# A change to a kernel

A Trainium2 kernel in raw Bass. Each change is traced through the code before it is run; then its result is given, and at the end why.

## The inputs

From the reference program:

~~~python
kernel_name = 'mk_seq_preln_d1_jaxref_r4_8b9ab8'
~~~

The reference program's inputs, by name, type and shape:

~~~text
L0_attn_x: float32 [2, 1024, 512]
L0_attn_Wq: float32 [512, 64]
L0_attn_Wk: float32 [512, 64]
L0_attn_Wv: float32 [512, 128]
L0_attn_Wo: float32 [128, 512]
L0_attn_Wb: float32 [512, 64]
L0_attn_bb: float32 [64]
L0_attn_Wd: float32 [512, 64]
L0_attn_bd: float32 [64]
L0_ffn_w1: float32 [1408, 512]
L0_ffn_w2: float32 [1408, 512]
L0_ffn_w3: float32 [512, 1408]
~~~

## The kernel

This version passes the check below. Parts that the changes do not touch are left out, as marked.

~~~python
import concourse.bass as bass
from concourse import mybir
from contextlib import ExitStack
class Steps:
    def __init__(self):
        self.n = 0
    def next(self):
        self.n += 1
        return self.n
def build_gated_delta_ternary_ffn(nc, x, Wq, Wk, Wv, Wo, Wb, bb, Wd, bd, w1, w2, w3, out):
    f32, f16, u32 = mybir.dt.float32, mybir.dt.float16, mybir.dt.uint32
    ALU, ACT, AX = mybir.AluOpType, mybir.ActivationFunctionType, mybir.AxisListType
    B, T, D = x.shape
    K, V, H = Wq.shape[1], Wv.shape[1], w1.shape[0]
    P = 128
    C = T // P
    DT, HT = D // P, H // P
    G = C // 2
    NL = 7
    FRONT = C - 2
    LN_EPS, Q_EPS = 1e-5, 1e-8
    WN = HT * D
    QU = 4
    SL = WN // QU
    XS = 2048.0
    HS = 64.0
    ROUND = 1.5 * 2.0 ** 23
    QS = 3
# ... lines 29 to 34 left out
    with ctx:
        def sb(name, shape, dt=f32):
            return ctx.enter_context(nc.sbuf_tensor(name, shape, dt))
        def pb(name, dt=f32, n=512):
            return ctx.enter_context(nc.psum_tensor(name, [P, n], dt))
        def sem(name):
            return ctx.enter_context(nc.semaphore(name))
        x_sb = sb("x_sb", [P, B, C, D])
        XT = DT * 512
        w_nat = sb("w_nat", [P, 3 * WN + XT])
        nat = [w_nat[:, at:at + WN] for at in (0, WN + XT, 2 * WN + XT)]
        w12T, w3T = sb("w12T", [P, 2 * DT, H], f16), sb("w3T", [P, HT, D], f16)
# ... lines 47 to 52 left out
        X = sb("X", [P, NL, 2 * P])
# ... lines 54 to 66 left out
        ident16 = ident[:, :].bitcast(f16)
        ones = sb("ones", [P, P])
        mask = sb("mask", [P, NL, P // 2])
        sc = sb("sc", [P, B, P])
        abs_part = sb("abs_part", [P, 3, QU])
        abs_sum = sb("abs_sum", [P, 3])
        gamma, inv = sb("gamma", [P, 3]), sb("inv", [P, 3])
        unround = sb("unround", [P, 1])
        q12 = sb("q12", [P, QS, 2, D], f16)
        spare = xn[:, 0, :, :].rearrange("p b d -> p (b d)").bitcast(f16).rearrange("p (s d) -> p s d", d=D)
        q3 = spare[:, 0:QS, :]
        GT = sb("GT", [P, P])
        S = sb("S", [P, V])
        oT = sb("oT", [P, B, P])
        hid = w_nat[:, 0:WN].bitcast(f16).rearrange("p (j s n) -> p s j n", s=2, j=HT)
        xT = w_nat[:, WN:WN + G * XT].bitcast(f16).rearrange("p (g s t n) -> p g s t n", g=G, s=2, t=DT)
        gap = w_nat[:, WN:WN + XT]
        abs_out = [w12T[:, DT * k:DT * k + DT, 2 * P:2 * P + SL // DT] for k in range(2)]
        abs3_out = [w3T[:, HT - 6 + 3 * k:HT - 3 + 3 * k, :].rearrange("p a n -> p (a n)")[:, 0:SL].rearrange(
            "p (t n) -> p t n", t=DT) for k in range(2)]
        xnT_tail = gap.rearrange("p (a t b n) -> p a t b n", a=2, t=DT, b=B)
        late = xnT[:, :, :, :, :].rearrange("p a t b n -> p (a t b n)")
        sig = late[:, 0:2 * 512].rearrange("p (s n) -> p s n", s=2)
        hid32 = late[:, 2 * 512:4 * 512].rearrange("p (s n) -> p s n", s=2)
        X_odd = w12T[:, :, H - 4 * P:H].bitcast(f32)
        class Scratch:
            def __init__(self, flat):
                self.zkd, self.sp = (
                    flat[:, 2 * n * P:2 * (n + 1) * P].rearrange("p (a n) -> p a n", a=2) for n in range(2))
                self.e_b, self.e_d, self.z_abs, self.z_pos, self.z_ln, self.u_1 = (
                    flat[:, n * P:(n + 1) * P] for n in range(4, 10))
        w3T_flat = w3T[:, :, :].rearrange("p a n -> p (a n)").bitcast(f32)
        scratch_front = [Scratch(w3T_flat[:, (HT - 6) * D // 2:HT * D // 2]),
                         Scratch(w3T_flat[:, 0:10 * P])]
        scratch_tail = [Scratch(nat[2][:, (2 + 3 * k) * D:(5 + 3 * k) * D]) for k in range(2)]
        bank = [pb(f"ffn{n}") for n in range(3)]
        lev, oc, pd = pb("lev", n=1024), pb("oc", n=1024), pb("pd")
        pab = [lev[:, b * 512:(b + 1) * 512] for b in range(B)]
# ... lines 105 to 109 left out
        bias_in = sem("bias_in")
# ... lines 111 to 113 left out
        stats_ready, rstd_ready = sem("stats_ready"), sem("rstd_ready")
        xn0_ready, xn1_ready = sem("xn0_ready"), sem("xn1_ready")
        tile_T = sem("tile_T")
        xnT0_ready, xnT1_ready = sem("xnT0_ready"), sem("xnT1_ready")
        proj_done, v_done, v_stored = sem("proj_done"), sem("v_done"), sem("v_stored")
        z_copied, z_ready, beta_ready, u_ready = (sem("z_copied"), sem("z_ready"), sem("beta_ready"),
                                                  sem("u_ready"))
        stored = sem("stored")
        abs_done, abs_summed, sums_spread = sem("abs_done"), sem("abs_summed"), sem("sums_spread")
        ABS12, ABS3 = slice(0, 2), slice(2, 3)
        ABS_ACT = (3, 4, 5, 6, 7, 8, 9, 12)
        rounded12, rounded3 = sem("rounded12"), sem("rounded3")
        quantised12, quantised3 = sem("quantised12"), sem("quantised3")
        w12_in = [sem(f"w12_in{n}") for n in range(QS)]
        w3_in = [sem(f"w3_in{n}") for n in range(QS)]
        factors_ready, chain_ready, levels_done = sem("factors_ready"), sem("chain_ready"), sem("levels_done")
        scores_ready, gt_ready, o_done = sem("scores_ready"), sem("gt_ready"), sem("o_done")
        state_ready, oT_ready, attn_done = sem("state_ready"), sem("oT_ready"), sem("attn_done")
        stats2_ready, rstd2_ready, xn2_ready = sem("stats2_ready"), sem("rstd2_ready"), sem("xn2_ready")
        xhi_ready, xlo0_ready, xlo1_ready, xT_in = (sem("xhi_ready"), sem("xlo0_ready"), sem("xlo1_ready"),
# ... lines 134 to 138 left out
        def kept(c, a, b):
            return store[:, c, a * P:b * P]
        def FG(c, l):
            if l == 0:
                return kept(c, 1, 3)
            return X_odd[:, l - 1, :] if c == 1 else X[:, l - 1, :]
        def F(c, l):
            return FG(c, l)[:, 0:P]
        def Gk(c, l):
            return FG(c, l)[:, P:2 * P]
        def query_beta(c):
            return store[:, c, :].rearrange("p (a n) -> p a n", n=P)[:, 0:4:3, :]
        def half(b):
            return slice(b * K, (b + 1) * K)
        def second(ap, l):
            return ap.rearrange("p (n two h) -> p n two h", two=2, h=2 ** l)[:, :, 1, :]
        def level(ap, l):
            return ap.rearrange("p (n h) -> p n h", h=2 ** l)
# ... lines 157 to 159 left out
        def tot_of(c, l):
            return tot[:, c % 2, off[l - 1]:off[l]]
        def factors(c, l):
            n = P // 2 ** (l + 1)
            at = 2 * (2 * P - P // 2 ** l * 2)
            return tmk[:, c % 2, at:at + 4 * n]
        def scratch(c):
            return scratch_front[c % 2] if c < FRONT else scratch_tail[c - FRONT]
        def turned(c):
            return (xnT if c < FRONT else xnT_tail)[:, c % 2, :, :, :]
        def t_bank(c, b):
            return bank[b] if c < FRONT else pd
        def z_bank(c):
            return bank[2] if c < FRONT else pd
        def wo_bank(c, b):
            return bank[b] if c == 0 else pab[b]
        def sums_at(which):
            return pd[:, which] if which is ABS3 else bank[0][:, which]
        UNITS = HT + DT
        PE_AFTER = {"levels": (2, 8), "o": (4, 10), "wo": (5, 11)}
        DVE_AFTER = {"chain0": (0, 6), "chain1": (1, 7), "masks": (2, 8), "state": (4, 10),
                     "norm2": (5, 11), "apply": (6, 12), "xlo": (7, 13)}
        ACT_AFTER = {"gt": (2, 8), "oT": (4, 10), "xhi": (7, 13)}
        POOL_AFTER = {"fetch": (0, 3), "norm2": (6, 12), "xlo": (7, 13)}
        TAIL_G = 1
        PE_TAIL = {"turn0": (5, 9), "turn1": (6, 10), "z": (7, 11), "v": (8, 12)}
        ACT_TAIL = {"norm0": (4, 5), "turned0": (6, 10), "zcopy": (8, 12), "exps": (11, 12)}
        DVE_TAIL = {"mean_var": (2, 3), "norm1": (4, 5), "turned1": (6, 10), "gates": (12, 13),
                    "vcopy": (8, 12)}
        W12_FRONT = 5
        W12_AT = {0: (5,), 1: (6, 7), 2: (8, 9), 3: (10,)}
        W3_AT = {5: (0, 1), 6: (2, 3), 7: (4, 5), 8: (6, 7), 9: (8, 9), 10: (10,)}
        R12_AT = {0: (5, 6), 1: (7, 8), 2: (9, 10)}
        R3_AT = {3: (0, 1), 4: (2, 3), 5: (4, 5), 6: (6, 7)}
        R3_CUT = (0, 5 * P, H)
        def stages(after, u):
            return [(s, k) for s in after for k in range(2) if after[s][k] == u]
        def tile(c, b):
            return x_sb[:, b, c, :]
        def xT_tile(c, b):
            at = 2 * (c % 2) + b
            return xT[:, c // 2, :, :, at * P:(at + 1) * P].rearrange("p s t n -> p (s t) n")
        def tiles(ap):
            return ap.rearrange("p (t n) -> p t n", t=DT)
        carried = Steps()
        def carry_wait():
            n = carried.next()
            nc.vector.memset(idle[:, n - 1:n], 0.0)
        block = ctx.enter_context(nc.Block())
        @block.sync
        def _(sp_):
            def load_x(c):
                for b in range(B):
                    sp_.dma_start(x_sb[:, b, c, :], x_v[:, b, c, :]).then_inc(x_in[c], 16)
            def load_w(n, h):
                if n < 2:
                    at = slice(0, 6) if h == 0 else slice(6, HT)
                    sp_.dma_start(nat[n].rearrange("p (j c) -> p j c", j=HT)[:, at, :], wn_v[n][:, at, :]
                                  ).then_inc(w_in[n][h], 16)
                else:
                    at = slice(2 * h, 2 * h + 2)
                    sp_.dma_start(nat[2].rearrange("p (t r) -> p t r", t=DT)[:, at, :], w3_v[:, at, :]
                                  ).then_inc(w_in[n][h], 16)
            load_x(0)
            for dst, w in ((wqk[:, :, 0:K], Wq), (wqk[:, :, K:2 * K], Wk), (wbd[:, :, 0:K], Wb),
                           (wbd[:, :, K:2 * K], Wd)):
                sp_.dma_start(dst, w.rearrange("(t p) k -> p t k", p=P)).then_inc(weights_in, 16)
            load_x(1)
            load_x(2)
            sp_.dma_start(wv[:, :, :], Wv.rearrange("(t p) k -> p t k", p=P)).then_inc(wv_in, 16)
            load_w(0, 0)
            for b in range(B):
                rows = slice(b * K, (b + 1) * K)
                sp_.dma_start(bias[rows, 0:1], bb.rearrange("(k o) -> k o", o=1)).then_inc(bias_in, 16)
                sp_.dma_start(bias[rows, 1:2], bd.rearrange("(k o) -> k o", o=1)).then_inc(bias_in, 16)
            load_x(3)
            load_w(0, 1)
# ... lines 237 to 239 left out
            load_w(1, 1)
            sp_.dma_start(wo[:, :], Wo).then_inc(wo_in, 16)
            load_w(2, 0)
            load_w(2, 1)
            load_x(6)
            load_x(7)
            def turn_x(c):
                for b in range(B):
                    sp_.wait_ge((xlo0_ready, xlo1_ready)[b], c + 1)
                    sp_.dma_start_transpose(xT_tile(c, b), xs[:, b, :, :].rearrange("p s n -> p (s n)")
                                            ).then_inc(xT_in, 16)
            def turn_w12(j):
                sp_.wait_ge(quantised12, j + 1)
                sp_.dma_start_transpose(w12T[:, :, j * P:(j + 1) * P],
                                        q12[:, j % QS, :, :].rearrange("p a n -> p (a n)")
                                        ).then_inc(w12_in[j % QS], 16)
            def turn_w3(j):
                sp_.wait_ge(quantised3, j + 1)
                sp_.dma_start_transpose(w3T[:, j, :].rearrange("p (t n) -> p t n", t=DT), q3[:, j % QS, :]
                                        ).then_inc(w3_in[j % QS], 16)
            def store_y(g, m):
                sp_.wait_ge(y_ready, 4 * g + m + 1)
                sp_.dma_start(out_v[:, m % 2, 2 * g + m // 2, :],
                              x_sb[:, m % 2, 2 * g + m // 2, :]).then_inc(y_stored, 16)
            turn_x(0)
            turn_w12(0)
            turn_x(1)
            for j in range(1, W12_FRONT):
                turn_w12(j)
            for g in range(G):
                for u in range(UNITS):
                    if g == 0:
                        for j in W12_AT.get(u, ()):
                            turn_w12(j)
                        for j in W3_AT.get(u, ()):
                            turn_w3(j)
                    if g < G - 1:
# ... lines 277 to 279 left out
                    if u >= HT:
                        store_y(g, u - HT)
            sp_.wait_ge(y_stored, 16 * 4 * G)
        @block.gpsimd
        def _(pool):
            st = Steps()
            def link(ins):
                ins.then_inc(pool_steps, 1)
                pool.wait_ge(pool_steps, st.next())
# ... lines 289 to 313 left out
            def norm(c):
                pool.wait_ge(stats_ready, c + 1)
                link(rstd(c, c, mv, rs, 1.0))
                nc.gpsimd.tensor_scalar(shift[:, c:c + 1], mv[:, c, 0, 0:1], rs[:, c, 0:1], -1.0,
                                        ALU.mult, ALU.mult).then_inc(rstd_ready, 1)
            def gates(c):
                s = scratch(c)
                pool.wait_ge(z_copied, c + 1)
                pool.wait_ge(bias_in, 64)
                nc.gpsimd.tensor_scalar(s.z_pos, s.zkd[:, 1, :], bias[:, 1:2], 0.0, ALU.add, ALU.max)
                pool.wait_ge(z_ready, c + 1)
                pool.wait_ge(u_ready, c + 1)
                link(nc.gpsimd.tensor_tensor(s.sp[:, 0, :], s.u_1, s.e_d, ALU.subtract))
                link(nc.gpsimd.tensor_tensor(s.sp[:, 1, :], s.z_pos, s.z_ln, ALU.add))
                link(nc.gpsimd.tensor_tensor(s.sp[:, 1, :], s.sp[:, 1, :], s.sp[:, 0, :], ALU.subtract))
                nc.gpsimd.tensor_tensor(kept(c, 2, 3), s.sp[:, 1, :], s.zkd[:, 0, :], ALU.mult)
                pool.wait_ge(beta_ready, c + 1)
                nc.gpsimd.tensor_tensor(kept(c, 1, 2), kept(c, 0, 1), kept(c, 3, 4),
                                        ALU.mult).then_inc(stored, 1)
            def fetch(c):
                pool.wait_ge(beta_ready, c + 1)
                if c > 1:
                    pool.wait_ge(state_ready, c - 1)
                for l in range(NL):
                    t = (kept(c, 3, 4) if l == 0 else tot_of(c, l)).rearrange("p (n two) -> p n two", two=2)
                    m = factors(c, l).rearrange("p (a n two) -> p a n two", a=2, two=2)
                    prod = nc.gpsimd.tensor_tensor(tot_of(c, l + 1), t[:, :, 0], t[:, :, 1], ALU.mult)
                    if l < NL - 1:
                        prod.then_inc(pool_steps, 1)
                    nc.gpsimd.tensor_copy(m[:, 0, :, 1], t[:, :, 0])
                    turn = nc.gpsimd.tensor_copy(m[:, 1, :, 0], t[:, :, 1])
                    if l < NL - 1:
                        pool.wait_ge(pool_steps, st.next())
                turn.then_inc(factors_ready, 1)
            def norm2(c):
                pool.wait_ge(stats2_ready, c + 1)
                rstd(c, C + c, mv2, rs2, XS).then_inc(rstd2_ready, 1)
            def attn(s, c):
                if s == "fetch":
                    fetch(c)
                if s == "norm2":
                    norm2(c)
                if s == "xlo":
                    xlo(c)
            def xlo(c):
                if c > 0:
                    pool.wait_ge(xT_in, 16 * B * c)
                pool.wait_ge(xhi_ready, B * c + 1)
                nc.gpsimd.tensor_tensor(xs[:, 0, 1, :], xn2[:, 0, :], xs[:, 0, 0, :],
                                        ALU.subtract).then_inc(xlo0_ready, 1)
# ... lines 364 to 369 left out
            make_masks(range(2))
            gates(0)
            fetch(0)
            gates(1)
            norm(4)
            fetch(1)
            gates(2)
            norm(5)
            gates(3)
            norm2(0)
            xlo(0)
            norm2(1)
            xlo(1)
            gates(4)
            gates(5)
            for u in range(UNITS):
                for s, k in stages(POOL_AFTER, u):
                    attn(s, 2 + k)
            for g in range(1, G - 1):
                fetch(2 * g + 2)
                if g == TAIL_G:
                    for k in range(2):
                        norm(FRONT + k)
                fetch(2 * g + 3)
                norm2(2 * g + 2)
                xlo(2 * g + 2)
                norm2(2 * g + 3)
                if g == TAIL_G:
                    gates(FRONT)
                xlo(2 * g + 3)
                if g == TAIL_G:
                    gates(FRONT + 1)
        @block.scalar
        def _(act):
            st = Steps()
            def link(ins):
                ins.then_inc(act_steps, 1)
                act.wait_ge(act_steps, st.next())
            nc.scalar.preload_act_table_set("natural_log_exp_and_others")
            def evacuate_T(c):
                act.wait_ge(tile_T, 2 * c + 1)
                if c > 1:
                    act.wait_ge(v_done, c - 1)
                nc.scalar.activation(turned(c)[:, :, 0, :], tiles(t_bank(c, 0)[:, :]), ACT.Copy
                                     ).then_inc(xnT0_ready, 1)
                if c < FRONT:
                    act.wait_ge(tile_T, 2 * c + 2)
                    nc.scalar.activation(turned(c)[:, :, 1, :], tiles(t_bank(c, 1)[:, :]), ACT.Copy
                                         ).then_inc(xnT1_ready, 1)
            def vcopy(c):
                act.wait_ge(v_done, c + 1)
                nc.scalar.activation(kept(c, 4, 6), pd[:, 0:B * V], ACT.Copy).then_inc(v_stored, 1)
            def apply(c):
                act.wait_ge(rstd_ready, c + 1)
                if c > 1:
                    act.wait_ge(tile_T, 2 * c - 3)
                nc.scalar.activation(xn[:, c % 2, 0, :], tile(c, 0), ACT.Identity, scale=rs[:, c, 0:1],
                                     bias=shift[:, c:c + 1]).then_inc(xn0_ready, 1)
            def zcopy(c):
                s = scratch(c)
                if 1 < c < FRONT:
                    act.wait_ge(stored, c - 1)
                act.wait_ge(proj_done, c + 1)
                z = z_bank(c)[:, :].rearrange("p (a b n) -> p a b n", a=2, b=B)
                for b in range(B):
                    nc.scalar.activation(query_beta(c)[half(b), :, :], z[0:K, :, b, :], ACT.Copy)
                    copied = nc.scalar.activation(s.zkd[half(b), :, :], z[K:2 * K, :, b, :], ACT.Copy)
                copied.then_inc(z_copied, 1)
            def exps(c):
                s = scratch(c)
                act.wait_ge(z_copied, c + 1)
                nc.scalar.activation(s.z_abs, s.zkd[:, 1, :], ACT.Abs, bias=bias[:, 1:2])
                link(nc.scalar.activation(s.e_b, kept(c, 3, 4), ACT.Exp, scale=-1.0, bias=bias[:, 0:1]))
                link(nc.scalar.activation(s.e_d, s.z_abs, ACT.Exp, scale=-1.0))
                nc.scalar.activation(s.z_ln, s.e_d, ACT.Ln, bias=ones[:, 0:1]).then_inc(z_ready, 1)
            def absum(i):
                n, q = i // QU, i % QU
                act.wait_ge(w_in[n][q // 2], 16)
                k = ABS_ACT.index(i)
                if k > 1:
                    act.wait_ge(abs_done, k - 1)
                if n == 2:
                    act.wait_ge(stored, FRONT - 1)
                nc.scalar.activation((abs3_out if n == 2 else abs_out)[k % 2], tiles(nat[n][:, q * SL:(q + 1) * SL]), ACT.Abs,
                                     accum_out=abs_part[:, n, q:q + 1]).then_inc(abs_done, 1)
            def sign12(j):
                act.wait_ge(rounded12, j + 1)
                if j >= QS:
                    act.wait_ge(w12_in[j % QS], 16 * (j // QS))
                for n in range(2):
                    done = nc.scalar.activation(q12[:, j % QS, n, :], nat[n][:, j * D:(j + 1) * D], ACT.Sign,
                                                bias=unround[:, 0:1])
                done.then_inc(quantised12, 1)
            def sign3(j):
                act.wait_ge(rounded3, DT if j < 5 else 2 * DT)
                if j >= QS:
                    act.wait_ge(w3_in[j % QS], 16 * (j // QS))
                nc.scalar.activation(tiles(q3[:, j % QS, :]),
                                     nat[2].rearrange("p (t r) -> p t r", t=DT)[:, :, j * P:(j + 1) * P], ACT.Sign,
                                     bias=unround[:, 0:1]).then_inc(quantised3, 1)
            def attn(s, c):
                if s == "gt":
                    act.wait_ge(levels_done, c + 1)
                    nc.scalar.activation(GT[:, :], gt_at, ACT.Copy).then_inc(gt_ready, 1)
                if s == "oT":
                    act.wait_ge(o_done, c + 1)
                    if c > 0:
                        act.wait_ge(attn_done, c)
                    nc.scalar.activation(oT[:, :, :], oc[:, :].rearrange("p (b n) -> p b n", b=B)[:, :, 0:P],
                                         ACT.Copy).then_inc(oT_ready, 1)
                if s == "xhi":
                    if c > 0:
                        act.wait_ge(xT_in, 16 * B * c)
                    for b in range(B):
                        act.wait_ge(xn2_ready, B * c + b + 1)
                        nc.scalar.activation(xs[:, b, 0, :], xn2[:, b, :], ACT.Copy).then_inc(xhi_ready, 1)
            act.wait_ge(filled, 1)
            apply(0)
            evacuate_T(0)
            apply(1)
            zcopy(0)
            evacuate_T(1)
            act.wait_ge(bias_in, 64)
            link(nc.scalar.activation(bias[:, 0:1], bias[:, 0:1], ACT.Copy, scale=-1.0))
            exps(0)
# ... lines 495 to 506 left out
            attn("gt", 0)
            absum(3)
            absum(4)
            zcopy(3)
            absum(5)
            attn("oT", 0)
            evacuate_T(4)
            exps(3)
            apply(5)
            attn("gt", 1)
            vcopy(3)
            absum(6)
            absum(7)
            zcopy(4)
            attn("oT", 1)
            evacuate_T(5)
            attn("xhi", 0)
            vcopy(4)
            exps(4)
            zcopy(5)
            sign12(0)
            attn("xhi", 1)
            exps(5)
            vcopy(5)
            sign12(1)
            sign12(2)
            sign12(3)
            absum(8)
            absum(9)
            sign12(4)
            def tail(s, c):
                if s == "norm0":
                    apply(c)
                if s == "turned0":
                    evacuate_T(c)
                if s == "zcopy":
                    zcopy(c)
                if s == "exps":
                    exps(c)
            def group(g):
                for u in range(UNITS):
                    if u < HT:
                        act.wait_ge(gate_done, g * HT + u + 1)
                        if g * HT + u > 1:
                            act.wait_ge(hid_ready, g * HT + u - 1)
                        nc.scalar.activation(sig[:, u % 2, :], bank[2 * u % 3][:, :], ACT.Sigmoid,
                                             scale=1.0 / XS).then_inc(sig_ready, 1)
                    if 1 <= u <= HT:
                        act.wait_ge(hid_ready, g * HT + u)
                        if u == 1 and g > 0:
                            act.wait_ge(down_done, g * DT)
                        nc.scalar.activation(hid[:, 0, u - 1, :], hid32[:, (u - 1) % 2, :],
                                             ACT.Copy).then_inc(hi_ready, 1)
                    if g == 0:
                        for j in W12_AT.get(u, ()):
                            sign12(j)
                        for j in W3_AT.get(u, ()):
                            sign3(j)
                    if g < G - 1:
                        for s, k in stages(ACT_AFTER, u):
                            attn(s, 2 * g + 2 + k)
                    if g == TAIL_G:
                        for s, k in stages(ACT_TAIL, u):
                            tail(s, FRONT + k)
# ... lines 571 to 573 left out
        def _(dve):
            st = Steps()
            def link(ins):
                ins.then_inc(dve_steps, 1)
                dve.wait_ge(dve_steps, st.next())
# ... lines 579 to 587 left out
            def mean_var(c):
                dve.wait_ge(x_in[c], 32)
                statistics(c, stats, mv, stats_ready)
            def apply(c):
                dve.wait_ge(rstd_ready, c + 1)
                if c > 1:
                    dve.wait_ge(tile_T, 2 * c - 2)
                nc.vector.tensor_scalar(xn[:, c % 2, 1, :], tile(c, 1), mv[:, c, 1, 0:1], rs[:, c, 1:2],
                                        ALU.subtract, ALU.mult).then_inc(xn1_ready, 1)
            def evacuate_T(c):
                dve.wait_ge(tile_T, 2 * c + 2)
                if c > 1:
                    dve.wait_ge(v_done, c - 1)
                nc.vector.tensor_copy(turned(c)[:, :, 1, :], tiles(t_bank(c, 1)[:, :])).then_inc(xnT1_ready, 1)
            def vcopy(c):
                dve.wait_ge(v_done, c + 1)
                nc.vector.tensor_copy(kept(c, 4, 6), pd[:, 0:B * V]).then_inc(v_stored, 1)
            def gates(c):
                s = scratch(c)
                dve.wait_ge(z_ready, c + 1)
                nc.vector.tensor_scalar(s.u_1, s.e_d, 1.0, -1.0, ALU.add, ALU.add).then_inc(u_ready, 1)
                link(nc.vector.tensor_scalar(s.e_b, s.e_b, 1.0, None, ALU.add))
                nc.vector.reciprocal(kept(c, 3, 4), s.e_b).then_inc(beta_ready, 1)
            def absum(i):
                n, q = i // QU, i % QU
                dve.wait_ge(w_in[n][q // 2], 16)
                return nc.vector.tensor_reduce(abs_part[:, n, q:q + 1], nat[n][:, q * SL:(q + 1) * SL], AX.X,
                                               ALU.add, apply_absolute_value=True)
            def sum_up(which):
                dve.wait_ge(abs_done, ABS_ACT.index(which.stop * QU))
                nc.vector.tensor_reduce(abs_sum[:, which], abs_part[:, which, :], AX.X,
                                        ALU.add).then_inc(abs_summed, 1)
            def steps(which):
                dve.wait_ge(sums_spread, which.stop - 1)
                link(nc.vector.tensor_scalar(gamma[:, which], sums_at(which), 1.0 / (H * D), Q_EPS,
                                             ALU.mult, ALU.add))
                link(nc.vector.reciprocal(inv[:, which], gamma[:, which]))
            def round12(j):
                for n in range(2):
                    at = nat[n][:, j * D:(j + 1) * D]
                    done = nc.vector.tensor_scalar(at, at, inv[:, n:n + 1], ROUND, ALU.mult, ALU.add)
                done.then_inc(rounded12, 1)
            def round3(k):
                t, h = k % DT, k // DT
                at = nat[2][:, t * H + R3_CUT[h]:t * H + R3_CUT[h + 1]]
                nc.vector.tensor_scalar(at, at, inv[:, 2:3], ROUND, ALU.mult, ALU.add).then_inc(rounded3, 1)
            def chain(c, levels):
                for l in levels:
                    n, h = P // 2 ** (l + 1), 2 ** l
                    step = nc.vector.tensor_tensor(
                        FG(c, l + 1).rearrange("p (n h) -> p n h", h=h),
                        FG(c, l).rearrange("p (n h) -> p n h", h=h),
                        factors(c, l).unsqueeze(2).broadcast_to([P, 4 * n, h]), ALU.mult)
                    if l < NL - 1:
                        link(step)
                    else:
                        step.then_inc(chain_ready, 1)
            def attn(s, c):
                if s == "chain0":
                    dve.wait_ge(factors_ready, c + 1)
                    dve.wait_ge(stored, c + 1)
                    if c > 1:
                        dve.wait_ge(o_done, c)
                    chain(c, range(0, 4))
                if s == "chain1":
                    chain(c, range(4, NL))
                if s == "masks":
                    dve.wait_ge(levels_done, c + 1)
                    if c > 0:
                        dve.wait_ge(o_done, c)
                    scores = lev[:, :].rearrange("p (b n) -> p b n", b=B)
                    for l in range(NL):
                        n, h = P // 2 ** (l + 1), 2 ** l
                        link(nc.vector.copy_predicated(
                            sc[:, :, :].rearrange("p b (n two h) -> p b n two h", two=2, h=h)[:, :, :, 1, :],
                            level(mask[:, l, :], l).unsqueeze(1).broadcast_to([P, B, n, h]).bitcast(u32),
                            scores[:, :, l * K:(l + 1) * K].rearrange("p b (n h) -> p b n h", h=h)))
                    dve.wait_ge(gt_ready, c + 1)
                    nc.vector.copy_predicated(
                        sc[:, :, :], ident[:, :].unsqueeze(1).broadcast_to([P, B, P]).bitcast(u32),
                        oc[:, :].rearrange("p (b n) -> p b n", b=B)[:, :, 0:P]).then_inc(scores_ready, 1)
                if s == "state":
                    dve.wait_ge(o_done, c + 1)
                    for b in range(B):
                        done = nc.vector.scalar_tensor_tensor(
                            S[half(b), :], S[half(b), :], tot_of(c, NL)[half(b), :], upd_at[half(b), :],
                            ALU.mult, ALU.add)
                    done.then_inc(state_ready, 1)
                if s == "norm2":
                    dve.wait_ge(attn_done, c + 1)
                    for b in range(B):
                        done = nc.vector.tensor_tensor(tile(c, b), tile(c, b), wo_bank(c, b)[:, :], ALU.add)
                    done.then_inc(resid_ready, 1)
                    dve.wait_ge(resid_ready, c + 1)
                    statistics(c, stats2, mv2, stats2_ready)
                if s == "apply":
                    dve.wait_ge(rstd2_ready, c + 1)
                    if c > 0:
                        dve.wait_ge(xhi_ready, B * c)
                        dve.wait_ge(xlo0_ready, c)
                        dve.wait_ge(xlo1_ready, c)
                    for b in range(B):
                        nc.vector.tensor_scalar(xn2[:, b, :], tile(c, b), mv2[:, c, b, 0:1], rs2[:, c, b:b + 1],
                                                ALU.subtract, ALU.mult).then_inc(xn2_ready, 1)
                if s == "xlo":
                    if c > 0:
                        dve.wait_ge(xT_in, 16 * B * c)
                    dve.wait_ge(xhi_ready, B * c + 2)
                    nc.vector.tensor_tensor(xs[:, 1, 1, :], xn2[:, 1, :], xs[:, 1, 0, :],
                                            ALU.subtract).then_inc(xlo1_ready, 1)
            def tail(s, c):
                if s == "mean_var":
                    mean_var(c)
                if s == "norm1":
                    apply(c)
                if s == "turned1":
                    evacuate_T(c)
                if s == "vcopy":
                    vcopy(c)
                if s == "gates":
                    gates(c)
# ... lines 709 to 711 left out
            nc.vector.memset(tmk[:, :, :], 1.0)
            nc.vector.memset(ones[:, :], 1.0).then_inc(filled, 1)
            mean_var(0)
            apply(0)
# ... lines 716 to 719 left out
            apply(2)
            absum(0)
            gates(0)
            apply(3)
            mean_var(4)
            absum(1)
            gates(1)
            link(absum(2))
            attn("chain0", 0)
            attn("chain1", 0)
            apply(4)
            mean_var(5)
            attn("masks", 0)
            gates(2)
            attn("chain0", 1)
            attn("chain1", 1)
            attn("state", 0)
            apply(5)
            gates(3)
            attn("masks", 1)
            attn("norm2", 0)
            attn("state", 1)
            attn("apply", 0)
            sum_up(ABS12)
            attn("norm2", 1)
            attn("xlo", 0)
            steps(ABS12)
            round12(0)
            attn("apply", 1)
            round12(1)
            attn("xlo", 1)
            round12(2)
            round12(3)
            gates(4)
            gates(5)
            round12(4)
            absum(10)
            link(absum(11))
            def group(g):
                for u in range(UNITS):
                    if u < HT:
                        dve.wait_ge(up_done, g * HT + u + 1)
                        dve.wait_ge(sig_ready, g * HT + u + 1)
                        if g * HT + u > 1:
                            dve.wait_ge(hi_ready, g * HT + u - 1)
                            dve.wait_ge(lo_ready, g * HT + u - 1)
                        nc.vector.scalar_tensor_tensor(hid32[:, u % 2, :], bank[(2 * u + 1) % 3][:, :],
                                                       HS / XS, sig[:, u % 2, :], ALU.mult,
                                                       ALU.mult).then_inc(hid_ready, 1)
                    if 1 <= u <= HT:
                        dve.wait_ge(hi_ready, g * HT + u)
                        nc.vector.tensor_tensor(hid[:, 1, u - 1, :], hid32[:, (u - 1) % 2, :],
                                                hid[:, 0, u - 1, :], ALU.subtract).then_inc(lo_ready, 1)
                    if u >= HT:
                        m = u - HT
                        dve.wait_ge(down_done, g * DT + m + 1)
                        y = tile(2 * g + m // 2, m % 2)
                        nc.vector.scalar_tensor_tensor(y, bank[(2 * HT + m) % 3][:, :], 1.0 / HS, y, ALU.mult,
                                                       ALU.add).then_inc(y_ready, 1)
                    if g == 0:
                        for j in R12_AT.get(u, ()):
                            round12(j)
                        if u == 1:
                            sum_up(ABS3)
                        if u == 3:
                            steps(ABS3)
                        for k in R3_AT.get(u, ()):
                            round3(k)
                    if g == TAIL_G:
                        for s, k in stages(DVE_TAIL, u):
                            tail(s, FRONT + k)
                    if g < G - 1:
                        for s, k in stages(DVE_AFTER, u):
                            attn(s, 2 * g + 2 + k)
            for g in range(G):
                group(g)
        @block.tensor
        def _(pe):
            pe.wait_ge(consts, 1)
            def transposes(c, b):
                pe.wait_ge((xn0_ready, xn1_ready)[b], c + 1)
                if c < FRONT:
                    if c > 0:
                        pe.wait_ge((xnT0_ready, xnT1_ready)[b], c)
                elif b == 0:
                    pe.wait_ge(v_stored, c)
                else:
                    pe.wait_ge(xnT0_ready, c + 1)
                for t in range(DT):
                    done = nc.tensor.transpose(t_bank(c, b)[:, t * P:(t + 1) * P], xn[:, c % 2, b, t * P:(t + 1) * P],
                                               ident[:, :])
                done.then_inc(tile_T, 1)
            def project_z(c):
                pe.wait_ge(xnT0_ready, c + 1)
                pe.wait_ge(xnT1_ready, c + 1)
                if c > 0:
                    pe.wait_ge(z_copied, c)
                for a, w in enumerate((wqk, wbd)):
                    for t in range(DT):
                        done = nc.tensor.matmul(z_bank(c)[:, a * 256:(a + 1) * 256], w[:, t, :],
                                                turned(c)[:, t, :, :], start=t == 0, stop=t == DT - 1)
                done.then_inc(proj_done, 1)
            def project_v(c):
                if c > 0:
                    pe.wait_ge(v_stored, c)
                if c >= FRONT:
                    pe.wait_ge(z_copied, c + 1)
                for b in range(B):
                    for t in range(DT):
                        done = nc.tensor.matmul(pd[:, b * V:(b + 1) * V], turned(c)[:, t, b, :], wv[:, t, :],
                                                start=t == 0, stop=t == DT - 1)
                done.then_inc(v_done, 1)
            def spread(which):
                pe.wait_ge(abs_summed, which.stop - 1)
                pe.wait_ge(*((v_stored, FRONT) if which is ABS3 else (xnT0_ready, FRONT)))
                nc.tensor.matmul(sums_at(which), ones[:, :], abs_sum[:, which], start=True, stop=True
                                 ).then_inc(sums_spread, 1)
            def attn(s, c):
                if s == "levels":
                    pe.wait_ge(chain_ready, c + 1)
                    if c > 0:
                        pe.wait_ge(state_ready, c)
                        pe.wait_ge(oT_ready, c)
                        if c > 1:
                            pe.wait_ge(resid_ready, c)
                    for l in range(NL):
                        for b in range(B):
                            nc.tensor.matmul(pab[b][:, l * K:(l + 1) * K], Gk(c, l)[half(b), :],
                                             second(F(c, l)[half(b), :], l), start=True, stop=True)
                    for b in range(B):
                        nc.tensor.matmul(pco[b][:, 0:P], Gk(c, 0)[half(b), :], kept(c, 0, 1)[half(b), :],
                                         start=True, stop=True)
                    nc.tensor.transpose(gt_at, Gk(c, NL), ident[:, :]).then_inc(levels_done, 1)
                if s == "o":
                    pe.wait_ge(scores_ready, c + 1)
                    pe.wait_ge(gt_ready, c + 1)
                    if c > 0:
                        pe.wait_ge(state_ready, c)
                    for b in range(B):
                        nc.tensor.matmul(pco[b][:, 0:P], S[half(b), :], F(c, NL)[half(b), :],
                                         start=True, stop=False)
                    for b in range(B):
                        nc.tensor.matmul(pco[b][:, 0:P], kept(c, 4 + b, 5 + b), sc[:, b, :],
                                         start=False, stop=True)
                    for b in range(B):
                        done = nc.tensor.matmul(upd_at[half(b), :], GT[:, half(b)], kept(c, 4 + b, 5 + b),
                                                start=True, stop=True)
                    done.then_inc(o_done, 1)
                if s == "wo":
                    pe.wait_ge(oT_ready, c + 1)
                    if c > 0:
                        pe.wait_ge(state_ready, c + 1)
                    else:
                        pe.wait_ge(xnT0_ready, FRONT - 1)
                        pe.wait_ge(xnT1_ready, FRONT - 1)
                    for b in range(B):
                        done = nc.tensor.matmul(wo_bank(c, b)[:, :], oT[:, b, :], wo[:, :], start=True, stop=True)
                    done.then_inc(attn_done, 1)
            def tail(s, c):
                if s == "turn0":
                    transposes(c, 0)
                if s == "turn1":
                    transposes(c, 1)
                if s == "z":
                    project_z(c)
                if s == "v":
                    project_v(c)
            def turn(c):
                for b in range(B):
                    transposes(c, b)
            def keep_warm(count):
                for _ in range(count):
                    nc.tensor.matmul(bank[2][:, 0:2 * P], ident16[:, 0:P], ident16[:, 0:2 * P], start=True, stop=True)
# ... lines 893 to 910 left out
            project_v(3)
            pe.wait_ge(wo_in, 16)
            attn("wo", 0)
            project_z(4)
            attn("o", 1)
            pe.wait_ge(resid_ready, 1)
            turn(5)
            attn("wo", 1)
            project_v(4)
            spread(ABS12)
            project_z(5)
            project_v(5)
            pe.wait_ge(z_copied, FRONT)
            keep_warm(30)
            def bank_free(g, n):
                m = n - 3
                if m < 0:
                    if n < 2 and g > 0:
                        pe.wait_ge(y_ready, g * DT - 1 + n)
                    return
                if m < 2 * HT:
                    pe.wait_ge(hid_ready if m % 2 else sig_ready, g * HT + m // 2 + 1)
                else:
                    pe.wait_ge(y_ready, g * DT + m - 2 * HT + 1)
            def group(g):
                if g == 0:
                    pe.wait_ge(z_copied, FRONT)
                pe.wait_ge(xT_in, 64 * g + 64)
                for u in range(UNITS):
                    if u < HT:
                        if g == 0:
                            pe.wait_ge(w12_in[u % QS], 16 * (u // QS + 1))
                        for a in range(2):
                            n = 2 * u + a
                            bank_free(g, n)
                            for t in range(DT):
                                for part in range(2):
                                    done = nc.tensor.matmul(
                                        bank[n % 3][:, :], w12T[:, a * DT + t, u * P:(u + 1) * P],
                                        xT[:, g, part, t, :],
                                        start=t == 0 and part == 0, stop=t == DT - 1 and part == 1)
                            done.then_inc((gate_done, up_done)[a], 1)
                    else:
                        m = u - HT
                        bank_free(g, 2 * HT + m)
                        for part in range(2):
                            for j in range(HT):
                                if m == 0:
                                    pe.wait_ge((hi_ready, lo_ready)[part], g * HT + j + 1)
                                    if g == 0 and part == 0:
                                        pe.wait_ge(w3_in[j % QS], 16 * (j // QS + 1))
                                done = nc.tensor.matmul(bank[(2 * HT + m) % 3][:, :],
                                                        hid[:, part, j, m * P:(m + 1) * P], w3T[:, j, :],
                                                        start=part == 0 and j == 0,
                                                        stop=part == 1 and j == HT - 1)
                        done.then_inc(down_done, 1)
                    if g < G - 1:
                        for s, k in stages(PE_AFTER, u):
                            attn(s, 2 * g + 2 + k)
                    if g == 0 and u == 2:
                        spread(ABS3)
                    if g == TAIL_G:
                        for s, k in stages(PE_TAIL, u):
                            tail(s, FRONT + k)
            for g in range(G):
                group(g)
_INS = ['L0_attn_x', 'L0_attn_Wq', 'L0_attn_Wk', 'L0_attn_Wv', 'L0_attn_Wo', 'L0_attn_Wb', 'L0_attn_bb',
        'L0_attn_Wd', 'L0_attn_bd', 'L0_ffn_w1', 'L0_ffn_w2', 'L0_ffn_w3']
def kernel(**inputs):
    import numpy as _np
# ... lines 981 to 986 left out
    for name in _INS:
        a = _np.ascontiguousarray(inputs[name])
        arrays[f"in_{name}_dram"] = a
        args.append(nc.dram_tensor(f"in_{name}_dram", a.shape, _mybir.dt.from_np(a.dtype),
                                   kind="ExternalInput").ap())
    x = inputs['L0_attn_x']
    out = nc.dram_tensor("out_0_dram", x.shape, _mybir.dt.float32, kind="ExternalOutput").ap()
# ... lines 994 to 997 left out
~~~

## The check

Each version is built for the chip and then run in the instruction-level simulator with its race detector on. The run must end, and the outputs must be finite and agree with the reference within bounds. A version can fail by a data race, a semaphore race, a deadlock, NaN or inf, wrong values, a read of memory that it has not written, or a refusal by the build. The simulator fills memory that was never written with NaN and refuses most reads of bytes that still belong to an earlier tile.

## Change 1, to the kernel above

~~~diff
--- before.py
+++ after.py
@@ -82,8 +82,6 @@
         xT = w_nat[:, WN:WN + G * XT].bitcast(f16).rearrange("p (g s t n) -> p g s t n", g=G, s=2, t=DT)
         gap = w_nat[:, WN:WN + XT]
         abs_out = [w12T[:, DT * k:DT * k + DT, 2 * P:2 * P + SL // DT] for k in range(2)]
-        abs3_out = [w3T[:, HT - 6 + 3 * k:HT - 3 + 3 * k, :].rearrange("p a n -> p (a n)")[:, 0:SL].rearrange(
-            "p (t n) -> p t n", t=DT) for k in range(2)]
         xnT_tail = gap.rearrange("p (a t b n) -> p a t b n", a=2, t=DT, b=B)
         late = xnT[:, :, :, :, :].rearrange("p a t b n -> p (a t b n)")
         sig = late[:, 0:2 * 512].rearrange("p (s n) -> p s n", s=2)
@@ -120,8 +118,7 @@
                                                   sem("u_ready"))
         stored = sem("stored")
         abs_done, abs_summed, sums_spread = sem("abs_done"), sem("abs_summed"), sem("sums_spread")
-        ABS12, ABS3 = slice(0, 2), slice(2, 3)
-        ABS_ACT = (3, 4, 5, 6, 7, 8, 9, 12)
+        ABS_ACT = (3, 4, 5, 6, 7, 8, 9)
         rounded12, rounded3 = sem("rounded12"), sem("rounded3")
         quantised12, quantised3 = sem("quantised12"), sem("quantised3")
         w12_in = [sem(f"w12_in{n}") for n in range(QS)]
@@ -173,8 +170,6 @@
             return bank[2] if c < FRONT else pd
         def wo_bank(c, b):
             return bank[b] if c == 0 else pab[b]
-        def sums_at(which):
-            return pd[:, which] if which is ABS3 else bank[0][:, which]
         UNITS = HT + DT
         PE_AFTER = {"levels": (2, 8), "o": (4, 10), "wo": (5, 11)}
         DVE_AFTER = {"chain0": (0, 6), "chain1": (1, 7), "masks": (2, 8), "state": (4, 10),
@@ -186,11 +181,11 @@
         ACT_TAIL = {"norm0": (4, 5), "turned0": (6, 10), "zcopy": (8, 12), "exps": (11, 12)}
         DVE_TAIL = {"mean_var": (2, 3), "norm1": (4, 5), "turned1": (6, 10), "gates": (12, 13),
                     "vcopy": (8, 12)}
-        W12_FRONT = 5
-        W12_AT = {0: (5,), 1: (6, 7), 2: (8, 9), 3: (10,)}
-        W3_AT = {5: (0, 1), 6: (2, 3), 7: (4, 5), 8: (6, 7), 9: (8, 9), 10: (10,)}
-        R12_AT = {0: (5, 6), 1: (7, 8), 2: (9, 10)}
-        R3_AT = {3: (0, 1), 4: (2, 3), 5: (4, 5), 6: (6, 7)}
+        W12_FRONT = 3
+        W12_AT = {0: (3, 4), 1: (5, 6), 2: (7, 8), 3: (9, 10)}
+        W3_AT = {4: (0, 1), 5: (2, 3), 6: (4, 5), 7: (6, 7), 8: (8, 9), 9: (10,)}
+        R12_AT = {0: (9,), 1: (10,)}
+        R3_AT = {2: (0, 1), 3: (2, 3), 4: (4, 5), 5: (6, 7)}
         R3_CUT = (0, 5 * P, H)
         def stages(after, u):
             return [(s, k) for s in after for k in range(2) if after[s][k] == u]
@@ -380,11 +375,13 @@
             xlo(0)
             norm2(1)
             xlo(1)
+            fetch(2)
             gates(4)
             gates(5)
             for u in range(UNITS):
                 for s, k in stages(POOL_AFTER, u):
-                    attn(s, 2 + k)
+                    if (s, k) != ("fetch", 0):
+                        attn(s, 2 + k)
             for g in range(1, G - 1):
                 fetch(2 * g + 2)
                 if g == TAIL_G:
@@ -448,9 +445,7 @@
                 k = ABS_ACT.index(i)
                 if k > 1:
                     act.wait_ge(abs_done, k - 1)
-                if n == 2:
-                    act.wait_ge(stored, FRONT - 1)
-                nc.scalar.activation((abs3_out if n == 2 else abs_out)[k % 2], tiles(nat[n][:, q * SL:(q + 1) * SL]), ACT.Abs,
+                nc.scalar.activation(abs_out[k % 2], tiles(nat[n][:, q * SL:(q + 1) * SL]), ACT.Abs,
                                      accum_out=abs_part[:, n, q:q + 1]).then_inc(abs_done, 1)
             def sign12(j):
                 act.wait_ge(rounded12, j + 1)
@@ -513,10 +508,12 @@
             evacuate_T(4)
             exps(3)
             apply(5)
+            absum(6)
+            absum(7)
             attn("gt", 1)
             vcopy(3)
-            absum(6)
-            absum(7)
+            absum(8)
+            absum(9)
             zcopy(4)
             attn("oT", 1)
             evacuate_T(5)
@@ -530,10 +527,6 @@
             vcopy(5)
             sign12(1)
             sign12(2)
-            sign12(3)
-            absum(8)
-            absum(9)
-            sign12(4)
             def tail(s, c):
                 if s == "norm0":
                     apply(c)
@@ -613,15 +606,13 @@
                 dve.wait_ge(w_in[n][q // 2], 16)
                 return nc.vector.tensor_reduce(abs_part[:, n, q:q + 1], nat[n][:, q * SL:(q + 1) * SL], AX.X,
                                                ALU.add, apply_absolute_value=True)
-            def sum_up(which):
-                dve.wait_ge(abs_done, ABS_ACT.index(which.stop * QU))
-                nc.vector.tensor_reduce(abs_sum[:, which], abs_part[:, which, :], AX.X,
-                                        ALU.add).then_inc(abs_summed, 1)
-            def steps(which):
-                dve.wait_ge(sums_spread, which.stop - 1)
-                link(nc.vector.tensor_scalar(gamma[:, which], sums_at(which), 1.0 / (H * D), Q_EPS,
-                                             ALU.mult, ALU.add))
-                link(nc.vector.reciprocal(inv[:, which], gamma[:, which]))
+            def sum_up():
+                dve.wait_ge(abs_done, len(ABS_ACT))
+                nc.vector.tensor_reduce(abs_sum[:, :], abs_part[:, :, :], AX.X, ALU.add).then_inc(abs_summed, 1)
+            def steps():
+                dve.wait_ge(sums_spread, 1)
+                link(nc.vector.tensor_scalar(gamma[:, :], bank[0][:, 0:3], 1.0 / (H * D), Q_EPS, ALU.mult, ALU.add))
+                link(nc.vector.reciprocal(inv[:, :], gamma[:, :]))
             def round12(j):
                 for n in range(2):
                     at = nat[n][:, j * D:(j + 1) * D]
@@ -730,31 +721,35 @@
             apply(4)
             mean_var(5)
             attn("masks", 0)
-            gates(2)
             attn("chain0", 1)
             attn("chain1", 1)
+            gates(2)
             attn("state", 0)
             apply(5)
             gates(3)
+            absum(10)
             attn("masks", 1)
             attn("norm2", 0)
+            link(absum(11))
             attn("state", 1)
             attn("apply", 0)
-            sum_up(ABS12)
+            sum_up()
             attn("norm2", 1)
             attn("xlo", 0)
-            steps(ABS12)
+            steps()
             round12(0)
             attn("apply", 1)
             round12(1)
             attn("xlo", 1)
             round12(2)
             round12(3)
+            round12(4)
             gates(4)
             gates(5)
-            round12(4)
-            absum(10)
-            link(absum(11))
+            round12(5)
+            round12(6)
+            round12(7)
+            round12(8)
             def group(g):
                 for u in range(UNITS):
                     if u < HT:
@@ -779,10 +774,6 @@
                     if g == 0:
                         for j in R12_AT.get(u, ()):
                             round12(j)
-                        if u == 1:
-                            sum_up(ABS3)
-                        if u == 3:
-                            steps(ABS3)
                         for k in R3_AT.get(u, ()):
                             round3(k)
                     if g == TAIL_G:
@@ -829,10 +820,10 @@
                         done = nc.tensor.matmul(pd[:, b * V:(b + 1) * V], turned(c)[:, t, b, :], wv[:, t, :],
                                                 start=t == 0, stop=t == DT - 1)
                 done.then_inc(v_done, 1)
-            def spread(which):
-                pe.wait_ge(abs_summed, which.stop - 1)
-                pe.wait_ge(*((v_stored, FRONT) if which is ABS3 else (xnT0_ready, FRONT)))
-                nc.tensor.matmul(sums_at(which), ones[:, :], abs_sum[:, which], start=True, stop=True
+            def spread():
+                pe.wait_ge(abs_summed, 1)
+                pe.wait_ge(xnT0_ready, FRONT)
+                nc.tensor.matmul(bank[0][:, 0:3], ones[:, :], abs_sum[:, :], start=True, stop=True
                                  ).then_inc(sums_spread, 1)
             def attn(s, c):
                 if s == "levels":
@@ -917,7 +908,7 @@
             turn(5)
             attn("wo", 1)
             project_v(4)
-            spread(ABS12)
+            spread()
             project_z(5)
             project_v(5)
             pe.wait_ge(z_copied, FRONT)
@@ -967,8 +958,6 @@
                     if g < G - 1:
                         for s, k in stages(PE_AFTER, u):
                             attn(s, 2 * g + 2 + k)
-                    if g == 0 and u == 2:
-                        spread(ABS3)
                     if g == TAIL_G:
                         for s, k in stages(PE_TAIL, u):
                             tail(s, FRONT + k)
~~~

### Trace

1. Hunks in order.
 - `abs3_out` is removed (it lay in w3T).
 - `ABS12`/`ABS3` go; `ABS_ACT` has 7 entries.
 - `sums_at` goes (pd column 2).
 - `W12_FRONT` becomes 3, and W12_AT, W3_AT, R12_AT and R3_AT shift.
 - Pool: `fetch(2)` moves ahead of `gates(4)`, `gates(5)` and is skipped in the unit loop.
 - ACT `absum`: every output goes to `abs_out` (w12T); the wait `stored, FRONT - 1` is dropped.
 - ACT order: absum 6 to 9 come earlier; sign12(3), (4) go to the unit loop.
 - DVE: `sum_up`/`steps` work on three columns at once; gates(2), absum(10), absum(11) and round12 move.
 - PE: one `spread()` into `bank[0][:, 0:3]`; the second spread in group 0 is gone.

2. Sizes. Block indices run to 10, so HT = 11. x tiles use DT = 4, D = 512, H = 1408. WN = 5632, SL = 1408, SL // DT = 352. load_x reaches 7, so C = 8, G = 4, FRONT = 6.

3. Does `abs_out` collide in w12T? It covers columns 256 to 607, the blocks j = 2, 3, 4. turn_w12(2) waits on quantised12 of 3; sign12(2) waits on rounded12, which follows `steps()`, which follows `dve.wait_ge(abs_done, len(ABS_ACT))` = 7. All seven ACT sums are then complete. X_odd is columns 896 to 1407, disjoint. The two slots alternate under `act.wait_ge(abs_done, k - 1)`: k = 2 waits for 1, k = 6 waits for 5. That closes it.

4. Is abs_part complete at `sum_up()`? ACT's seven sums come through abs_done. DVE's own are 0, 1, 2 (linked), 10 and 11 (linked). The Trainium skill says a same-engine read after write on VectorE needs a semaphore; the link after absum(11) waits on its completion, and absum(10) precedes it in that strict-FIFO queue. The columns are 3 × QU, reduced to [P,3]. The output of spread is 3 columns of bank[0], one bank.

5. Is bank[0] free for spread and afterwards? `pe.wait_ge(xnT0_ready, FRONT)` shows turn(5) evacuated. The next writer is the gate matmul n = 0, where bank_free returns at once, but `pe.wait_ge(w12_in[u % QS], ...)` of 16 follows sign12(0), round12(0) and so `steps()`. Ordered. pd loses one user only.

6. Can the earlier sums deadlock? DVE `sum_up` now needs ACT absum(9), which sits after gt(1) and vcopy(3). The old sum_up needed absum(7), also after these. absum(8), (9) add only w_in[2][0] and abs_done. chain(1) now precedes gates(2) on DVE: it needs factors_ready 2 and stored 2, from Pool gates(1) and fetch(1), both before Pool gates(2). No cycle there. The omitted PE and ACT lines contain no changed text.

7. Weight schedule, group 0. sign12(3), (4) at u = 0 need rounded12 5 and w12_in[0], w12_in[1] at 16, from turns 0 and 1, already issued. sign12(6) at u = 1 needs w12_in[0] at 32, from turn 3 at u = 0. sign12(9), (10) at u = 3 need rounded12 10 and 11, from DVE at u = 0 and 1. PE at u = 3 needs turn 3; at u = 10 turn 10. sign3(0) at u = 4 needs rounded3 4, made at DVE u = 2, 3. sign3(5) at u = 6 needs 8, made at DVE u = 4, 5. sign3(10) at u = 9 needs w3_in[1] at 48, from turn 7 at u = 7. No hang.

8. hid block j overwrites nat[0] block j at u = j + 1. sign12(j) reads it at u = 3 at the latest for j = 9, 10; j = 3 is read at u = 0 and overwritten at u = 4. Each read precedes its overwrite on the ACT queue, with ACT's wait on gate_done at u = j between them, which goes back through w12_in and turn_w12(j) to quantised12; DVE's low half waits on hi_ready.

9. Moving `fetch(2)`: own hazards. It writes tot and factors in slot 0, guarded by `pool.wait_ge(state_ready, c - 1)` = 1, after chunk 0's chain and state. beta_ready 3 comes from DVE gates(2), earlier than anything DVE waits on Pool for there. Its own accesses are ordered.

10. What did the old position order? Formerly Pool ran gates(4), gates(5), fetch(2), so factors_ready 3 came behind gates(5), including gates' links and its final waits. DVE `chain0` for chunk 2 at u = 0 does `dve.wait_ge(factors_ready, c + 1)` = 3. Now factors_ready 3 precedes gates(4) and gates(5). Which later access relied on that?

11. gates(5) uses `scratch_front[1]`, `w3T_flat[:, 0:10 * P]`, 1280 fp32 = 2560 fp16 columns, i.e. w3T blocks 0 to 4: zkd in block 0, sp in block 1. gates(4) uses blocks 5 to 10. turn_w3(j) writes block j. The last Pool accesses in gates(5) write `s.sp[:, 1, :]`, then read it and `s.zkd[:, 0, :]`. Who orders turn_w3(0) after that?

12. Follow turn_w3(0) back. SP: `sp_.wait_ge(quantised3, j + 1)`. ACT sign3(0): `act.wait_ge(rounded3, DT ...)`. DVE round3(0..3) at u = 2, 3. DVE waits before that:
 - up_done, sig_ready, hi_ready, lo_ready (PE, ACT, DVE work);
 - chain0(2): factors_ready 3 (before gates(4)), stored 3 (gates(2)), o_done 2;
 - masks(2): levels_done 3 and gt_ready 3, which go back to chain_ready 3.
 None reaches Pool gates(5).

13. Other routes. PE waits `z_copied, FRONT` (ACT) and xT_in 64, whose Pool part is xlo(1), before fetch(2). ACT's highest stored wait is now zcopy(5) with 4; the dropped wait reached only 5, gates(4). stored 6 is waited for by nothing before turn_w3(0). DVE gates(5) gives beta_ready to Pool, an edge in the wrong direction. SP's omitted lines in the unit loop stand after turn_w3 in the same unit.

14. The first later sign of Pool is factors_ready 4 (fetch(3)), awaited by chain0(3) at DVE u = 6, and rstd2_ready 3, awaited also at u = 6. round3 ends at u = 5, and the hid_ready 7 that ACT awaits at u = 7 is raised before both waits, so turns 0 to 7 escape both. Block 0 (zkd) is read by Pool and written by DMA with no edge; block 1 (sp) is written by both. turn_w3(5), block 5, is likewise unordered against gates(4). In time Pool probably finishes well before u = 4, so the values may be right, but no semaphore states it.

15. Weighing. Sums, banks, counts and the rotation of q12 and q3 hold. The moved `fetch(2)` takes away the only edge from Pool gates(4)/gates(5) to the w3T transposes, and W3_AT moves those one unit earlier. The dropped stored wait also removes the other edge for gates(4). Since the edge is missing on every schedule, a detector that follows semaphores should report a data race on w3T, between gates(5) and turn_w3(0). The doubt left is a detector that judges by simulated time only.

Verdict before the run: it fails with a data race (chance of passing: 20 in 100).

### Result

The version failed with a data race.

~~~text
RaceCondition: Single-core race (core 0)
WRITE(w3T) without proper synchronization with prior op READ(w3T) which is Pool instruction #173, but this WRITE is only synchronized with Pool instructions through #166. The current op is SDMA packets on HWDGE queue of SP (qSPDynamicHW) engines 0,1,2,3,4,5,6,7,8,9,10,11,12,13,14,15 (#47 on engine 0).
Prior Instruction I-496 :  PL TensorScalarPtr wait:S[bias_in]>=64 out=[dt.float32@w3T_set+896:[[2816, 128], [1, 128]]] in=[dt.float32@w3T_set+128:[[2816, 128], [1, 128]], dt.float32@bias_set+1:[[2, 128], [1, 1]], 0] op0=AluOpType.add reverse0=False op1=AluOpType.max reverse1=False apply_transpose=False is_tensor_scalar_addr=False is_scalar_tensor_tensor=False is_tensor_tensor_scan=False negate_second_output=False 
Current Instruction I-115 :  SP DmaTransposeAnt wait:S[quantised3]>=1 out=[dt.float16@w3T_set:[[5632, 128], [128, 4], [1, 128]]] in=[dt.float16@xn_set:[[4096, 128], [1, 512]]] tile_src_rows=16 tile_src_cols=128  update:S[w3_in0]+=16
~~~

## Trying a fix

Steps 10 to 14 found it: Prior Instruction I-496 is gates(5) writing `z_pos` at +896; its zkd read at +128 is Pool #173. I-115 is turn_w3(0), covered through #166. Waiting for `stored` of FRONT inside `turn_w3` covers both scratches and every block, keeping the moved `fetch(2)`.

~~~diff
--- before.py
+++ after.py
@@ -250,4 +250,5 @@
                                         ).then_inc(w12_in[j % QS], 16)
             def turn_w3(j):
+                sp_.wait_ge(stored, FRONT)
                 sp_.wait_ge(quantised3, j + 1)
                 sp_.dma_start_transpose(w3T[:, j, :].rearrange("p (t n) -> p t n", t=DT), q3[:, j % QS, :]
~~~

The sixth `stored` increment sits on the last Pool instruction of gates(5), behind gates(4), so every w3T scratch access precedes the transposes. Increments 7 and 8 come later on Pool, after the counted six. No cycle appears: gates(5) needs ACT exps(5) and DVE gates(5), both ahead of group 0, and xlo(1) needs only turn_x(0). The left-out lines may still alias a buffer whose schedule moved, a risk that stays small. Chance of passing: 88 in 100.

The patched version passed the check.

The pass bears out that one wait on `stored` is enough for both scratches; the patched version was not run on a chip. It cures the fault, since the first wait orders turn_w3(0) and all that SP issues behind it, and the repeats hold nothing more. Given up is the overlap of gates(5) with the w3T transposes. "xlo(1) needs only turn_x(0)" is false: it also waits for `xhi_ready` of 3.

## Why change 1 failed

The rule is the check's, and the Trainium skill agrees: engines run in parallel and only semaphores order them. Before the change `fetch(2)` followed gates(5) on Pool, so `factors_ready` of 3 covered both gates calls before `round3`; a count vouches only for work ahead of its increment. A chip has no edge either, so a late Pool would read overwritten bytes; how often is not run.

The trace in hindsight. Steps 10 to 14 decided it: the old `fetch(2)` position carried the edge, and step 14 named block 0. One false detail is in step 11: "gates(4) uses blocks 5 to 10". `Scratch` takes 10 × 128 = 1280 fp32 columns, 2560 fp16, so blocks 5 to 9. The second pair, `turn_w3(5)` against gates(4), is not in the message; the same `stored` wait covers it in the patched version. Step 15's doubt about a detector that judges by time only is settled: this one follows semaphores. Its "only edge" holds for gates(5) alone: gates(4) also had the dropped `stored` wait, as the step's next sentence says. Step 6 leaned on left-out PE and ACT lines, and step 13 did not see the left-out SP lines; the runs contradict neither.

To carry over. When an instruction that increments a semaphore is moved ahead of other work on its queue, list every wait on that count and check which buffers of the overtaken work, here scratch aliased on a DMA destination, it had been protecting.
